# Rework of the AdaLN-FFN schedule: row gather with on-chip transpose, a three-pair PSUM ring, down-projection interleaved with gate/up, and a split tail for the last unit

A Trainium2 kernel in raw Bass, reviewed for correctness before it was run.

## The reference

~~~python
import numpy as np
import jax
import jax.numpy as jnp
def _softmax(x, axis=-1):
    return jax.nn.softmax(x, axis=axis)
def _gelu(x):
    return jax.nn.gelu(x, approximate=True)
def _silu(x):
    return jax.nn.silu(x)
def _sigmoid(x):
    return jax.nn.sigmoid(x)
def _layernorm(x, axis=-1, eps=1e-05):
    m = jnp.mean(x, axis=axis, keepdims=True)
    v = jnp.var(x, axis=axis, keepdims=True)
    return (x - m) / jnp.sqrt(v + eps)
def _scatter_add(tgt, idx, src, axis=0):
    return tgt.at[idx].add(src)
def _segment_sum(src, seg, n):
    return jax.ops.segment_sum(src, seg, n)
kernel_name = 'mk_adaln_ffn_d1_seqx_r8_c01dde'
def setup_inputs(seed: int=0):
    np.random.seed(seed)
    _w = jnp.asarray
    def _rec_inputs():
        import jax
        import jax.numpy as jnp
        _rk = jax.random.key(seed)
        x = -7.109e-05 + 0.9999 * jax.random.normal(jax.random.fold_in(_rk, 1), (32, 32, 256), jnp.float32)
        _lenS = 32 - jax.random.randint(jax.random.fold_in(_rk, 7), (32,), 0, max(1, 32 // 4) + 1, jnp.int32)
        _lenS2 = 32 - jax.random.randint(jax.random.fold_in(_rk, 8), (32,), 0, max(1, 32 // 4) + 1, jnp.int32)
        itok_B_1_198 = jax.random.randint(jax.random.fold_in(_rk, 11), (32,), 1, 199, jnp.int32)
        return (x, itok_B_1_198)
    x, itok_B_1_198 = _rec_inputs()
    def _L0_cond_setup():
        import jax, jax.numpy as jnp
        import numpy as np
        B, C, T = (128, 32, 256)
        S, D = (200, 32)
        key = jax.random.key(seed)
        k1, k2, k3 = jax.random.split(key, 3)
        x = jax.random.normal(k1, (B, C, T), dtype=jnp.float32)
        conditions = jax.random.randint(k2, (B,), 0, S, dtype=jnp.int64)
        weights = jax.random.normal(k3, (S, C, D), dtype=jnp.float32) / jnp.sqrt(jnp.float32(C))
        return {'x': x, 'conditions': conditions, 'weights': weights}
    _L0_cond_all = _L0_cond_setup()
    _L0_cond_in = {k: v for k, v in _L0_cond_all.items() if k in ('weights',)}
    del _L0_cond_all
    def _L0_ffn_setup():
        import jax, jax.numpy as jnp
        import numpy as np
        def _sparsify_2to4(h):
            B, S, I = h.shape
            g = h.reshape(B, S, I // 4, 4)
            a = jnp.abs(g)
            _, idx = jax.lax.top_k(a, 2)
            pos = jnp.arange(4)
            mask = (pos == idx[..., 0:1]) | (pos == idx[..., 1:2])
            return (g * mask.astype(g.dtype)).reshape(B, S, I)
        key = jax.random.key(seed)
        k1, k2, k3, k4 = jax.random.split(key, 4)
        B, S, H, I = (4, 256, 256, 1024)
        x = jax.random.normal(k1, (B, S, H), dtype=jnp.float32)
        w_gate = jax.random.normal(k2, (H, I), dtype=jnp.float32) / np.sqrt(H)
        w_up = jax.random.normal(k3, (H, I), dtype=jnp.float32) / np.sqrt(H)
        w_down = jax.random.normal(k4, (I, H), dtype=jnp.float32) / np.sqrt(I)
        return {'x': x, 'w_gate': w_gate, 'w_up': w_up, 'w_down': w_down}
    _L0_ffn_all = _L0_ffn_setup()
    _L0_ffn_in = {k: v for k, v in _L0_ffn_all.items() if k in ('w_gate', 'w_up', 'w_down')}
    del _L0_ffn_all
    return {'x': x, 'itok_B_1_198': itok_B_1_198, 'L0_cond_weights': _L0_cond_in['weights'], 'L0_ffn_w_gate': _L0_ffn_in['w_gate'], 'L0_ffn_w_up': _L0_ffn_in['w_up'], 'L0_ffn_w_down': _L0_ffn_in['w_down']}
def reference(x, itok_B_1_198, L0_cond_weights, L0_ffn_w_gate, L0_ffn_w_up, L0_ffn_w_down):
    import jax
    import jax.numpy as jnp
    def _L0_cond_ref(x, conditions, weights):
        import jax, jax.numpy as jnp
        import numpy as np
        B, C, T = (128, 32, 256)
        S, D = (200, 32)
        w = weights[conditions]
        return jnp.einsum('bct,bcd->bdt', x, w)
    def _L0_ffn_ref(x, w_gate, w_up, w_down):
        import jax, jax.numpy as jnp
        import numpy as np
        def _sparsify_2to4(h):
            B, S, I = h.shape
            g = h.reshape(B, S, I // 4, 4)
            a = jnp.abs(g)
            _, idx = jax.lax.top_k(a, 2)
            pos = jnp.arange(4)
            mask = (pos == idx[..., 0:1]) | (pos == idx[..., 1:2])
            return (g * mask.astype(g.dtype)).reshape(B, S, I)
        h = jax.nn.silu(jnp.einsum('bsh,hi->bsi', x, w_gate)) * jnp.einsum('bsh,hi->bsi', x, w_up)
        h_sparse = _sparsify_2to4(h)
        return jnp.einsum('bsi,ih->bsh', h_sparse, w_down)
    x = x + _L0_ffn_ref(_L0_cond_ref(x, itok_B_1_198, L0_cond_weights), L0_ffn_w_gate, L0_ffn_w_up, L0_ffn_w_down)
    return x
_drawn_inputs = setup_inputs
def setup_inputs(seed=0):
    import zlib
    import numpy as np
    out = dict(_drawn_inputs(seed))
    spreads = {}
    factors = {}
    for name, (base, spread) in spreads.items():
        noise = np.random.default_rng([zlib.crc32(name.encode()), seed]).standard_normal(out[name].shape)
        drawn = base * np.exp(spread * noise) if base else spread * noise
        out[name] = jnp.asarray(drawn.astype(out[name].dtype))
    for name, factor in factors.items():
        out[name] = (out[name] * factor).astype(out[name].dtype)
    return out
~~~

## The kernel before

This version passed the check below.

~~~python
import concourse.bass as bass
from concourse import mybir
from contextlib import ExitStack
def adaln_ffn(nc: bass.Bass, x: bass.AP, cond: bass.AP, cond_w: bass.AP, w_gate: bass.AP,
              w_up: bass.AP, w_down: bass.AP, out: bass.AP):
    f32 = mybir.dt.float32
    f32r = mybir.dt.float32r
    bf16 = mybir.dt.bfloat16
    i32 = mybir.dt.int32
    ALU = mybir.AluOpType
    ACT = mybir.ActivationFunctionType
    P = 128
    B, C, T = x.shape
    S, _, D = cond_w.shape
    I = w_gate.shape[1]
    NB = P // C
    NG = B // NB
    KT = T // P
    M = 4
    NQ = I // (M * P)
    NH = 2
    TH = B * D // NH
    GH = NG // NH
    UNITS = [(half, q) for half in range(NH) for q in range(NQ)]
    PAIRS = len(UNITS) * M
    RING = 4
    HI, LO = 0, 1
    x_v = x.rearrange("(g b) c t -> (b c) g t", b=NB)
    out_v = out.rearrange("(g b) c t -> (b c) g t", b=NB)
    gate_v = w_gate.rearrange("(k p) (q n) -> p k q n", p=P, q=NQ)
    up_v = w_up.rearrange("(k p) (q n) -> p k q n", p=P, q=NQ)
    down_v = w_down.rearrange("(q p j) h -> p q (j h)", q=NQ, j=M)
    table_v = cond_w.rearrange("s c d -> (s c) d")
    ctx = ExitStack()
    with ctx:
        def sb(name, shape, dt):
            return ctx.enter_context(nc.sbuf_tensor(name, shape, dt))
        def sem(name):
            return ctx.enter_context(nc.semaphore(name))
        x_sb = sb("x_sb", [P, NG, T], f32)
        cond_sb = sb("cond_sb", [P, B], i32)
        chan = sb("chan", [P, 1], f32)
        index = sb("index", [P, NG], i32)
        mix = sb("mix", [P, NG, D], f32)
        mix_diag = sb("mix_diag", [P, NG, NB, D], f32)
        raw_w = [sb("gate_raw", [P, NQ, KT, M * P], f32), sb("up_raw", [P, NQ, KT, M * P], f32)]
        down_raw = sb("down_raw", [P, NQ, M * T], f32)
        w_hl = [sb("gate_hl", [P, 2, NQ, KT, M, P], f32r), sb("up_hl", [P, 2, NQ, KT, M, P], f32r)]
        down_hl = sb("down_hl", [P, NQ, M, 2, T], f32r)
        y_hl = sb("y_hl", [P, 2, NH, KT, TH], f32r)
        silu = sb("silu", [P, 2, TH], f32)
        h = sb("h", [P, 2, M, TH], f32)
        a = sb("a", [P, M, TH], f32)
        wins = sb("wins", [P, 3, 2, TH], bf16)
        sums = sb("sums", [P, 2, 2, TH], bf16)
        count = sb("count", [P, 2, 2, TH], bf16)
        h_hl = sb("h_hl", [P, len(UNITS), 2, M, TH], f32r)
        bank = [ctx.enter_context(nc.psum_tensor(f"bank{i}", [P, TH], f32)) for i in range(2 * RING)]
        cond_in = sem("cond_in")
        x_in = [sem(f"x_in{i}") for i in range(NH)]
        w_in = [[sem(f"gate_in{q}") for q in range(NQ)], [sem(f"up_in{q}") for q in range(NQ)]]
        down_in = sem("down_in")
        chan_done = sem("chan_done")
        index_done = sem("index_done")
        mix_in = [sem(f"mix_in{g}") for g in range(NG)]
        zero_done = sem("zero_done")
        diag_done = sem("diag_done")
        mixed = sem("mixed")
        y_hi = sem("y_hi")
        y_lo = sem("y_lo")
        w_hi = sem("w_hi")
        w_lo = [sem(f"w_lo{q}") for q in range(NQ)]
        down_hi = sem("down_hi")
        down_lo = sem("down_lo")
        pair_done = sem("pair_done")
        silu_done = sem("silu_done")
        h_done = sem("h_done")
        abs_done = sem("abs_done")
        chain = sem("chain")
        masked = sem("masked")
        h_hi = sem("h_hi")
        h_lo = sem("h_lo")
        down_done = sem("down_done")
        out_done = sem("out_done")
        stored = sem("stored")
        block = ctx.enter_context(nc.Block())
        def gate_bank(n):
            return bank[2 * (n % RING)]
        def up_bank(n):
            return bank[2 * (n % RING) + 1]
        def y_bank(half, k):
            return bank[2 * (RING - 1) + k]
        def down_bank(g):
            return bank[g % (2 * RING)]
        W_ORDER = [(q, w) for q in range(NQ) for w in range(2)]
        @block.sync
        def _(sp):
            sp.dma_start(x_sb[:, 0:GH, :], x_v[:, 0:GH, :]).then_inc(x_in[0], 16)
            sp.dma_start(raw_w[1][:, 0], up_v[:, :, 0, :]).then_inc(w_in[1][0], 16)
            sp.dma_start(raw_w[0][:, 1], gate_v[:, :, 1, :]).then_inc(w_in[0][1], 16)
            sp.dma_start(x_sb[:, GH:NG, :], x_v[:, GH:NG, :]).then_inc(x_in[1], 16)
            sp.dma_start(down_raw[:], down_v).then_inc(down_in, 16)
            for g in range(NG):
                sp.wait_ge(out_done, g + 1)
                sp.dma_start(out_v[:, g, :], x_sb[:, g, :]).then_inc(stored, 16)
            sp.wait_ge(stored, 16 * NG)
        @block.gpsimd
        def _(pool):
            pool.iota(chan[:], pattern=[[0, 1]], base=0, channel_multiplier=1,
                      allow_small_or_imprecise_dtypes=True).then_inc(chan_done, 1)
            nc.gpsimd.memset(mix_diag[:], 0.0).then_inc(zero_done, 1)
            pool.wait_ge(index_done, 1)
            for g in range(NG):
                nc.gpsimd.indirect_dma_start(
                    out=mix[:, g, :], out_offset=None, in_=table_v,
                    in_offset=bass.IndirectOffsetOnAxis(ap=index[:, g:g + 1], axis=0),
                ).then_inc(mix_in[g], 16)
            for n, (q, w) in enumerate(W_ORDER):
                if q == 0:
                    continue
                pool.wait_ge(w_in[w][q], 16)
                pool.wait_ge(w_hi, n + 1)
                for k in range(KT):
                    last = nc.gpsimd.tensor_tensor(
                        w_hl[w][:, LO, q, k],
                        raw_w[w][:, q, k].rearrange("p (g j) -> p j g", j=M),
                        w_hl[w][:, HI, q, k].bitcast(f32), ALU.subtract)
                last.then_inc(w_lo[q], 1)
            for q in range(NQ):
                pool.wait_ge(down_hi, q + 1)
                nc.gpsimd.tensor_tensor(
                    down_hl[:, q, :, LO, :], down_raw[:, q].rearrange("p (j h) -> p j h", j=M),
                    down_hl[:, q, :, HI, :].bitcast(f32), ALU.subtract).then_inc(down_lo, 1)
        @block.scalar
        def _(act):
            act.dma_start(cond_sb[:], cond.partition_broadcast(P)).then_inc(cond_in, 16)
            act.dma_start(raw_w[0][:, 0], gate_v[:, :, 0, :]).then_inc(w_in[0][0], 16)
            act.dma_start(raw_w[1][:, 1], up_v[:, :, 1, :]).then_inc(w_in[1][1], 16)
            def high_weights(q, w):
                act.wait_ge(w_in[w][q], 16)
                for k in range(KT):
                    last = nc.scalar.activation(w_hl[w][:, HI, q, k],
                                                raw_w[w][:, q, k].rearrange("p (g j) -> p j g", j=M),
                                                ACT.Copy)
                last.then_inc(w_hi, 1)
            def high_y(half):
                for k in range(KT):
                    act.wait_ge(mixed, KT * half + k + 1)
                    nc.scalar.activation(y_hl[:, HI, half, k], y_bank(half, k)[:], ACT.Copy).then_inc(y_hi, 1)
            def high_down():
                act.wait_ge(down_in, 16)
                for q in range(NQ):
                    nc.scalar.activation(down_hl[:, q, :, HI, :],
                                         down_raw[:, q].rearrange("p (j h) -> p j h", j=M),
                                         ACT.Copy).then_inc(down_hi, 1)
            def gate_silu(n):
                act.wait_ge(pair_done, n + 1)
                if n >= 2:
                    act.wait_ge(h_done, n - 1)
                nc.scalar.activation(silu[:, n % 2], gate_bank(n)[:], ACT.Silu).then_inc(silu_done, 1)
            def absolute(u):
                act.wait_ge(h_done, M * (u + 1))
                if u >= 1:
                    act.wait_ge(masked, u)
                nc.scalar.activation(a[:], h[:, u % 2], ACT.Abs).then_inc(abs_done, 1)
            def high_h(u):
                act.wait_ge(masked, u + 1)
                nc.scalar.activation(h_hl[:, u, HI], h[:, u % 2], ACT.Copy).then_inc(h_hi, 1)
            high_weights(0, 0)
            high_y(0)
            high_weights(0, 1)
            high_weights(1, 0)
            high_weights(1, 1)
            high_y(1)
            for u in range(len(UNITS)):
                for j in range(M):
                    gate_silu(M * u + j)
                    if u >= 1 and j == M - 1:
                        high_h(u - 1)
                absolute(u)
                if u == 0:
                    high_down()
            high_h(len(UNITS) - 1)
        @block.vector
        def _(dve):
            steps = [0]
            def step(instruction):
                steps[0] += 1
                instruction.then_inc(chain, 1)
            def settle():
                dve.wait_ge(chain, steps[0])
            dve.wait_ge(chan_done, 1)
            dve.wait_ge(cond_in, 16)
            cond_v = cond_sb[:].rearrange("p (g b) -> p b g", b=NB)
            for b in range(NB):
                rows = slice(b * C, (b + 1) * C)
                step(nc.vector.tensor_scalar(index[rows, :], cond_v[rows, b, :], float(C), float(-b * C),
                                             ALU.mult, ALU.add))
            settle()
            nc.vector.tensor_scalar(index[:], index[:], chan[:], None, ALU.add).then_inc(index_done, 1)
            def diagonal(half):
                dve.wait_ge(zero_done, 1)
                tiles = slice(half * GH, (half + 1) * GH)
                for g in range(half * GH, (half + 1) * GH):
                    dve.wait_ge(mix_in[g], 16)
                for b in range(NB):
                    rows = slice(b * C, (b + 1) * C)
                    last = nc.vector.tensor_copy(mix_diag[rows, tiles, b, :], mix[rows, tiles, :])
                    last.then_inc(diag_done, 1)
            def low_weights(q, w):
                n = W_ORDER.index((q, w))
                dve.wait_ge(w_in[w][q], 16)
                dve.wait_ge(w_hi, n + 1)
                for k in range(KT):
                    last = nc.vector.tensor_tensor(
                        w_hl[w][:, LO, q, k],
                        raw_w[w][:, q, k].rearrange("p (g j) -> p j g", j=M),
                        w_hl[w][:, HI, q, k].bitcast(f32), ALU.subtract)
                last.then_inc(w_lo[q], 1)
            def low_y(half):
                for k in range(KT):
                    dve.wait_ge(mixed, KT * half + k + 1)
                    dve.wait_ge(y_hi, KT * half + k + 1)
                    nc.vector.tensor_tensor(y_hl[:, LO, half, k], y_bank(half, k)[:],
                                            y_hl[:, HI, half, k].bitcast(f32), ALU.subtract).then_inc(y_lo, 1)
            def product(n):
                u, j = divmod(n, M)
                if j == 0 and u >= 2:
                    dve.wait_ge(h_lo, u - 1)
                dve.wait_ge(silu_done, n + 1)
                nc.vector.tensor_tensor(h[:, u % 2, j], up_bank(n)[:], silu[:, n % 2],
                                        ALU.mult).then_inc(h_done, 1)
            def compare(u):
                dve.wait_ge(abs_done, u + 1)
                if u >= 1:
                    settle()
                step(nc.vector.tensor_tensor(wins[:, 0], a[:, 0:2], a[:, 2:4], ALU.is_ge))
                step(nc.vector.tensor_tensor(wins[:, 1], a[:, 0:2], a[:, 3:1:-1], ALU.is_ge))
                step(nc.vector.tensor_tensor(wins[:, 2], a[:, 0::2], a[:, 1::2], ALU.is_ge))
            def tally(u):
                settle()
                step(nc.vector.tensor_tensor(sums[:, 0], wins[:, 0], wins[:, 1], ALU.add))
                step(nc.vector.tensor_tensor(sums[:, 1], wins[:, 1], wins[:, 0, ::-1], ALU.add))
                settle()
                if u >= 1:
                    dve.wait_ge(masked, u)
                step(nc.vector.tensor_tensor(count[:, 0], sums[:, :, 0], wins[:, 2], ALU.add))
                step(nc.vector.tensor_tensor(count[:, 1], sums[:, :, 1], wins[:, 2], ALU.subtract))
            def mask(u):
                settle()
                hu = h[:, u % 2]
                for j, (cnt, op, bound) in enumerate([(count[:, 0, 0], ALU.is_ge, 2.0),
                                                      (count[:, 1, 0], ALU.is_ge, 1.0),
                                                      (count[:, 1, 1], ALU.is_le, 0.0),
                                                      (count[:, 0, 1], ALU.is_le, 1.0)]):
                    last = nc.vector.scalar_tensor_tensor(hu[:, j], cnt, bound, hu[:, j], op, ALU.mult)
                    if j < M - 1:
                        step(last)
                last.then_inc(masked, 1)
            def low_h(u):
                dve.wait_ge(masked, u + 1)
                dve.wait_ge(h_hi, u + 1)
                nc.vector.tensor_tensor(h_hl[:, u, LO], h[:, u % 2], h_hl[:, u, HI].bitcast(f32),
                                        ALU.subtract).then_inc(h_lo, 1)
            def output(g):
                dve.wait_ge(down_done, g + 1)
                step(nc.vector.tensor_tensor(x_sb[:, g, :], down_bank(g)[:, T:2 * T], x_sb[:, g, :], ALU.add))
                settle()
                nc.vector.tensor_tensor(x_sb[:, g, :], down_bank(g)[:, 0:T], x_sb[:, g, :],
                                        ALU.add).then_inc(out_done, 1)
            diagonal(0)
            low_weights(0, 0)
            low_y(0)
            low_weights(0, 1)
            diagonal(1)
            low_y(1)
            for u in range(len(UNITS) + 1):
                stages = [compare, tally, mask, low_h]
                for j in range(M):
                    if u < len(UNITS):
                        product(M * u + j)
                    if u >= 1:
                        stages[j](u - 1)
            for g in range(NG):
                output(g)
        @block.tensor
        def _(pe):
            def mixing(half):
                pe.wait_ge(x_in[half], 16)
                if half > 0:
                    pe.wait_ge(y_lo, KT * half)
                pe.wait_ge(diag_done, NB * (half + 1))
                for k in range(KT):
                    for i in range(GH):
                        g = half * GH + i
                        last = nc.tensor.matmul(y_bank(half, k)[:, i * P:(i + 1) * P],
                                                x_sb[:, g, k * P:(k + 1) * P],
                                                mix_diag[:, g].rearrange("p b d -> p (b d)"),
                                                start=True, stop=True)
                    last.then_inc(mixed, 1)
            def split_product(dst, stationary, moving):
                terms = [(HI, HI), (HI, LO), (LO, HI)]
                for k in range(KT):
                    for t, (s, m) in enumerate(terms):
                        last = nc.tensor.matmul(dst, stationary(s, k), moving(m, k),
                                                start=(k == 0 and t == 0), stop=(k == KT - 1 and t == 2))
                return last
            def gate_up(n):
                u, j = divmod(n, M)
                half, q = UNITS[u]
                if n >= RING:
                    pe.wait_ge(h_done, n - RING + 1)
                elif n == RING - 1:
                    pe.wait_ge(y_lo, KT * NH)
                if j == 0:
                    pe.wait_ge(y_lo, KT * (half + 1))
                for w, dst in ((0, gate_bank(n)), (1, up_bank(n))):
                    if n == 0 or (j == 0 and half == 0):
                        pe.wait_ge(w_lo[q], w + 1)
                        pe.wait_ge(w_hi, W_ORDER.index((q, w)) + 1)
                    last = split_product(dst[:], lambda s, k: w_hl[w][:, s, q, k, j],
                                         lambda m, k: y_hl[:, m, half, k])
                last.then_inc(pair_done, 1)
            def down(g, qs):
                half, i = divmod(g, GH)
                tokens = slice(i * P, (i + 1) * P)
                for q in qs:
                    u = half * NQ + q
                    pe.wait_ge(h_lo, u + 1)
                    for j in range(M):
                        first, end = q == 0 and j == 0, q == NQ - 1 and j == M - 1
                        nc.tensor.matmul(down_bank(g)[:], h_hl[:, u, HI, j, tokens],
                                         down_hl[:, q, j].rearrange("p s h -> p (s h)"),
                                         start=first, stop=end, skip_group_check=True)
                        last = nc.tensor.matmul(down_bank(g)[:, 0:T], h_hl[:, u, LO, j, tokens],
                                                down_hl[:, q, j, HI], start=False, stop=end,
                                                skip_group_check=True)
                if qs[-1] == NQ - 1:
                    last.then_inc(down_done, 1)
            mixing(0)
            for n in range(PAIRS):
                if n == 2:
                    mixing(1)
                gate_up(n)
            pe.wait_ge(down_lo, NQ)
            for g in range(GH):
                if g == 0:
                    pe.wait_ge(h_done, PAIRS - 2)
                down(g, range(NQ))
            pe.wait_ge(h_done, PAIRS)
            for q in range(NQ):
                for g in range(GH, NG):
                    down(g, [q])
_INS = ["x", "itok_B_1_198", "L0_cond_weights", "L0_ffn_w_gate", "L0_ffn_w_up", "L0_ffn_w_down"]
def kernel(**inputs):
    import numpy as _np
    import concourse.bacc as _bacc
    from concourse import mybir as _mybir
    from concourse.bass_utils import run_bass_kernel_spmd as _run
    nc = _bacc.Bacc("TRN2", target_bir_lowering=False, num_devices=1)
    arrays, args = {}, []
    for name in _INS:
        array = _np.ascontiguousarray(inputs[name])
        arrays[f"in_{name}"] = array
        args.append(nc.dram_tensor(f"in_{name}", array.shape, _mybir.dt.from_np(array.dtype),
                                   kind="ExternalInput").ap())
    out = nc.dram_tensor("out", inputs["x"].shape, _mybir.dt.float32, kind="ExternalOutput").ap()
    adaln_ffn(nc, *args, out)
    result = _run(nc, [arrays], core_ids=[0])
    return result.results[0]["out"]
~~~

## The change

The change shortens the critical path at both ends of the kernel. One indirect DMA now gathers each batch's whole 32x32 condition matrix, and a VectorE transpose spreads it into the block-diagonal operand, using parts of `h` and `a` that are still idle as scratch. The gate/up ring shrinks to three bank pairs, so two banks serve the mixing step and then the first-half down-projections, which are interleaved with the last gate/up pairs. The last unit is masked in two token halves and multiplied directly in fp32, so the outputs can start earlier, and dummy matmuls warm the PE clock at the start.

~~~diff
--- before.py
+++ after.py
@@ -22,48 +22,53 @@
     TH = B * D // NH
     GH = NG // NH
     UNITS = [(half, q) for half in range(NH) for q in range(NQ)]
     PAIRS = len(UNITS) * M
-    RING = 4
+    RING = 3
+    BANKS = 8
+    WARM = 14
+    DOWN_AFTER = {11: [0], 13: [1], 14: [2], 15: [3]}
+    LAST = len(UNITS) - 1
+    TB = TH // 2
     HI, LO = 0, 1
     x_v = x.rearrange("(g b) c t -> (b c) g t", b=NB)
     out_v = out.rearrange("(g b) c t -> (b c) g t", b=NB)
     gate_v = w_gate.rearrange("(k p) (q n) -> p k q n", p=P, q=NQ)
     up_v = w_up.rearrange("(k p) (q n) -> p k q n", p=P, q=NQ)
     down_v = w_down.rearrange("(q p j) h -> p q (j h)", q=NQ, j=M)
-    table_v = cond_w.rearrange("s c d -> (s c) d")
+    table_v = cond_w.rearrange("s c d -> s (c d)")
     ctx = ExitStack()
     with ctx:
         def sb(name, shape, dt):
             return ctx.enter_context(nc.sbuf_tensor(name, shape, dt))
         def sem(name):
             return ctx.enter_context(nc.semaphore(name))
         x_sb = sb("x_sb", [P, NG, T], f32)
-        cond_sb = sb("cond_sb", [P, B], i32)
-        chan = sb("chan", [P, 1], f32)
-        index = sb("index", [P, NG], i32)
-        mix = sb("mix", [P, NG, D], f32)
-        mix_diag = sb("mix_diag", [P, NG, NB, D], f32)
+        cond_sb = sb("cond_sb", [B, 1], i32)
         raw_w = [sb("gate_raw", [P, NQ, KT, M * P], f32), sb("up_raw", [P, NQ, KT, M * P], f32)]
         down_raw = sb("down_raw", [P, NQ, M * T], f32)
         w_hl = [sb("gate_hl", [P, 2, NQ, KT, M, P], f32r), sb("up_hl", [P, 2, NQ, KT, M, P], f32r)]
         down_hl = sb("down_hl", [P, NQ, M, 2, T], f32r)
         y_hl = sb("y_hl", [P, 2, NH, KT, TH], f32r)
-        silu = sb("silu", [P, 2, TH], f32)
+        warm = sb("warm", [P, TH], bf16)
+        silu = sb("silu", [P, 3, TH], f32)
         h = sb("h", [P, 2, M, TH], f32)
-        a = sb("a", [P, M, TH], f32)
+        a = sb("a", [P, 2, M, TH], f32)
+        mix_row = h[0:B, 1, 0:2].rearrange("b m t -> b (m t)")
+        mix_c = h[0:C, 1, 2:4].rearrange("c m t -> c (m t)").rearrange("c (d b) -> c d b", b=B)
+        mix_diag = a[:, 1, 0:2].rearrange("p m t -> p (m t)").rearrange(
+            "p (g b d) -> p g b d", g=NG, b=NB)
         wins = sb("wins", [P, 3, 2, TH], bf16)
         sums = sb("sums", [P, 2, 2, TH], bf16)
         count = sb("count", [P, 2, 2, TH], bf16)
-        h_hl = sb("h_hl", [P, len(UNITS), 2, M, TH], f32r)
-        bank = [ctx.enter_context(nc.psum_tensor(f"bank{i}", [P, TH], f32)) for i in range(2 * RING)]
+        h_hl = sb("h_hl", [P, LAST, 2, M, TH], f32r)
+        bank = [ctx.enter_context(nc.psum_tensor(f"bank{i}", [P, TH], f32)) for i in range(BANKS)]
         cond_in = sem("cond_in")
         x_in = [sem(f"x_in{i}") for i in range(NH)]
         w_in = [[sem(f"gate_in{q}") for q in range(NQ)], [sem(f"up_in{q}") for q in range(NQ)]]
         down_in = sem("down_in")
-        chan_done = sem("chan_done")
-        index_done = sem("index_done")
-        mix_in = [sem(f"mix_in{g}") for g in range(NG)]
+        gather_sent = sem("gather_sent")
+        mix_in = sem("mix_in")
         zero_done = sem("zero_done")
         diag_done = sem("diag_done")
         mixed = sem("mixed")
         y_hi = sem("y_hi")
@@ -81,41 +86,42 @@
         h_hi = sem("h_hi")
         h_lo = sem("h_lo")
         down_done = sem("down_done")
         out_done = sem("out_done")
+        warm_zero = sem("warm_zero")
         stored = sem("stored")
         block = ctx.enter_context(nc.Block())
         def gate_bank(n):
             return bank[2 * (n % RING)]
         def up_bank(n):
             return bank[2 * (n % RING) + 1]
-        def y_bank(half, k):
-            return bank[2 * (RING - 1) + k]
+        def y_bank(k):
+            return bank[2 * RING + k]
         def down_bank(g):
-            return bank[g % (2 * RING)]
+            return bank[2 * RING + g % 2] if g < GH + 2 else bank[2 * ((PAIRS - 3) % RING) + g % 2]
         W_ORDER = [(q, w) for q in range(NQ) for w in range(2)]
         @block.sync
         def _(sp):
+            sp.dma_start(cond_sb[:], cond.rearrange("(b one) -> b one", one=1)).then_inc(cond_in, 16)
             sp.dma_start(x_sb[:, 0:GH, :], x_v[:, 0:GH, :]).then_inc(x_in[0], 16)
-            sp.dma_start(raw_w[1][:, 0], up_v[:, :, 0, :]).then_inc(w_in[1][0], 16)
+            sp.wait_ge(gather_sent, 1)
             sp.dma_start(raw_w[0][:, 1], gate_v[:, :, 1, :]).then_inc(w_in[0][1], 16)
+            sp.dma_start(raw_w[1][:, 1], up_v[:, :, 1, :]).then_inc(w_in[1][1], 16)
             sp.dma_start(x_sb[:, GH:NG, :], x_v[:, GH:NG, :]).then_inc(x_in[1], 16)
             sp.dma_start(down_raw[:], down_v).then_inc(down_in, 16)
             for g in range(NG):
                 sp.wait_ge(out_done, g + 1)
                 sp.dma_start(out_v[:, g, :], x_sb[:, g, :]).then_inc(stored, 16)
             sp.wait_ge(stored, 16 * NG)
         @block.gpsimd
         def _(pool):
-            pool.iota(chan[:], pattern=[[0, 1]], base=0, channel_multiplier=1,
-                      allow_small_or_imprecise_dtypes=True).then_inc(chan_done, 1)
-            nc.gpsimd.memset(mix_diag[:], 0.0).then_inc(zero_done, 1)
-            pool.wait_ge(index_done, 1)
-            for g in range(NG):
-                nc.gpsimd.indirect_dma_start(
-                    out=mix[:, g, :], out_offset=None, in_=table_v,
-                    in_offset=bass.IndirectOffsetOnAxis(ap=index[:, g:g + 1], axis=0),
-                ).then_inc(mix_in[g], 16)
+            nc.gpsimd.memset(warm[:], 0.0).then_inc(warm_zero, 1)
+            pool.wait_ge(cond_in, 16)
+            nc.gpsimd.indirect_dma_start(
+                out=mix_row, out_offset=None, in_=table_v,
+                in_offset=bass.IndirectOffsetOnAxis(ap=cond_sb[:], axis=0),
+                engine_sem=gather_sent,
+            ).then_inc(mix_in, 16)
             for n, (q, w) in enumerate(W_ORDER):
                 if q == 0:
                     continue
                 pool.wait_ge(w_in[w][q], 16)
@@ -132,11 +138,11 @@
                     down_hl[:, q, :, LO, :], down_raw[:, q].rearrange("p (j h) -> p j h", j=M),
                     down_hl[:, q, :, HI, :].bitcast(f32), ALU.subtract).then_inc(down_lo, 1)
         @block.scalar
         def _(act):
-            act.dma_start(cond_sb[:], cond.partition_broadcast(P)).then_inc(cond_in, 16)
             act.dma_start(raw_w[0][:, 0], gate_v[:, :, 0, :]).then_inc(w_in[0][0], 16)
-            act.dma_start(raw_w[1][:, 1], up_v[:, :, 1, :]).then_inc(w_in[1][1], 16)
+            act.wait_ge(gather_sent, 1)
+            act.dma_start(raw_w[1][:, 0], up_v[:, :, 0, :]).then_inc(w_in[1][0], 16)
             def high_weights(q, w):
                 act.wait_ge(w_in[w][q], 16)
                 for k in range(KT):
                     last = nc.scalar.activation(w_hl[w][:, HI, q, k],
@@ -145,68 +151,64 @@
                 last.then_inc(w_hi, 1)
             def high_y(half):
                 for k in range(KT):
                     act.wait_ge(mixed, KT * half + k + 1)
-                    nc.scalar.activation(y_hl[:, HI, half, k], y_bank(half, k)[:], ACT.Copy).then_inc(y_hi, 1)
+                    nc.scalar.activation(y_hl[:, HI, half, k], y_bank(k)[:], ACT.Copy).then_inc(y_hi, 1)
             def high_down():
                 act.wait_ge(down_in, 16)
                 for q in range(NQ):
                     nc.scalar.activation(down_hl[:, q, :, HI, :],
                                          down_raw[:, q].rearrange("p (j h) -> p j h", j=M),
                                          ACT.Copy).then_inc(down_hi, 1)
             def gate_silu(n):
                 act.wait_ge(pair_done, n + 1)
-                if n >= 2:
-                    act.wait_ge(h_done, n - 1)
-                nc.scalar.activation(silu[:, n % 2], gate_bank(n)[:], ACT.Silu).then_inc(silu_done, 1)
-            def absolute(u):
-                act.wait_ge(h_done, M * (u + 1))
-                if u >= 1:
-                    act.wait_ge(masked, u)
-                nc.scalar.activation(a[:], h[:, u % 2], ACT.Abs).then_inc(abs_done, 1)
+                if n >= 3:
+                    act.wait_ge(h_done, n - 2)
+                nc.scalar.activation(silu[:, n % 3], gate_bank(n)[:], ACT.Silu).then_inc(silu_done, 1)
+            def absolute(n):
+                u, j = divmod(n, M)
+                act.wait_ge(h_done, n + 1)
+                if j == 0 and u >= 2:
+                    act.wait_ge(masked, u - 1)
+                nc.scalar.activation(a[:, u % 2, j], h[:, u % 2, j], ACT.Abs).then_inc(abs_done, 1)
             def high_h(u):
                 act.wait_ge(masked, u + 1)
                 nc.scalar.activation(h_hl[:, u, HI], h[:, u % 2], ACT.Copy).then_inc(h_hi, 1)
             high_weights(0, 0)
             high_y(0)
             high_weights(0, 1)
-            high_weights(1, 0)
-            high_weights(1, 1)
-            high_y(1)
-            for u in range(len(UNITS)):
-                for j in range(M):
-                    gate_silu(M * u + j)
-                    if u >= 1 and j == M - 1:
-                        high_h(u - 1)
-                absolute(u)
-                if u == 0:
+            for n in range(PAIRS):
+                u, j = divmod(n, M)
+                gate_silu(n)
+                if n >= 1:
+                    absolute(n - 1)
+                if n == 0:
+                    high_weights(1, 0)
+                    high_y(1)
+                elif n == 1:
+                    high_weights(1, 1)
+                elif n == 4:
                     high_down()
-            high_h(len(UNITS) - 1)
+                if u >= 1 and j == M - 1:
+                    high_h(u - 1)
+            absolute(PAIRS - 1)
         @block.vector
         def _(dve):
             steps = [0]
             def step(instruction):
                 steps[0] += 1
                 instruction.then_inc(chain, 1)
             def settle():
                 dve.wait_ge(chain, steps[0])
-            dve.wait_ge(chan_done, 1)
-            dve.wait_ge(cond_in, 16)
-            cond_v = cond_sb[:].rearrange("p (g b) -> p b g", b=NB)
-            for b in range(NB):
-                rows = slice(b * C, (b + 1) * C)
-                step(nc.vector.tensor_scalar(index[rows, :], cond_v[rows, b, :], float(C), float(-b * C),
-                                             ALU.mult, ALU.add))
-            settle()
-            nc.vector.tensor_scalar(index[:], index[:], chan[:], None, ALU.add).then_inc(index_done, 1)
-            def diagonal(half):
+            def diagonal():
+                nc.vector.memset(mix_diag, 0.0).then_inc(zero_done, 1)
+                dve.wait_ge(mix_in, 16)
+                step(nc.vector.transpose(mix_c, mix_row.rearrange("b (c d) -> b d c", c=C)))
+                settle()
                 dve.wait_ge(zero_done, 1)
-                tiles = slice(half * GH, (half + 1) * GH)
-                for g in range(half * GH, (half + 1) * GH):
-                    dve.wait_ge(mix_in[g], 16)
                 for b in range(NB):
-                    rows = slice(b * C, (b + 1) * C)
-                    last = nc.vector.tensor_copy(mix_diag[rows, tiles, b, :], mix[rows, tiles, :])
+                    last = nc.vector.tensor_copy(mix_diag[b * C:(b + 1) * C, :, b, :],
+                                                 mix_c[:, :, b::NB].rearrange("c d g -> c g d"))
                     last.then_inc(diag_done, 1)
             def low_weights(q, w):
                 n = W_ORDER.index((q, w))
                 dve.wait_ge(w_in[w][q], 16)
@@ -220,41 +222,41 @@
             def low_y(half):
                 for k in range(KT):
                     dve.wait_ge(mixed, KT * half + k + 1)
                     dve.wait_ge(y_hi, KT * half + k + 1)
-                    nc.vector.tensor_tensor(y_hl[:, LO, half, k], y_bank(half, k)[:],
+                    nc.vector.tensor_tensor(y_hl[:, LO, half, k], y_bank(k)[:],
                                             y_hl[:, HI, half, k].bitcast(f32), ALU.subtract).then_inc(y_lo, 1)
             def product(n):
                 u, j = divmod(n, M)
                 if j == 0 and u >= 2:
                     dve.wait_ge(h_lo, u - 1)
                 dve.wait_ge(silu_done, n + 1)
-                nc.vector.tensor_tensor(h[:, u % 2, j], up_bank(n)[:], silu[:, n % 2],
+                nc.vector.tensor_tensor(h[:, u % 2, j], up_bank(n)[:], silu[:, n % 3],
                                         ALU.mult).then_inc(h_done, 1)
-            def compare(u):
-                dve.wait_ge(abs_done, u + 1)
+            def compare(u, t):
+                dve.wait_ge(abs_done, M * (u + 1))
                 if u >= 1:
                     settle()
-                step(nc.vector.tensor_tensor(wins[:, 0], a[:, 0:2], a[:, 2:4], ALU.is_ge))
-                step(nc.vector.tensor_tensor(wins[:, 1], a[:, 0:2], a[:, 3:1:-1], ALU.is_ge))
-                step(nc.vector.tensor_tensor(wins[:, 2], a[:, 0::2], a[:, 1::2], ALU.is_ge))
-            def tally(u):
-                settle()
-                step(nc.vector.tensor_tensor(sums[:, 0], wins[:, 0], wins[:, 1], ALU.add))
-                step(nc.vector.tensor_tensor(sums[:, 1], wins[:, 1], wins[:, 0, ::-1], ALU.add))
+                au = a[:, u % 2, :, t]
+                step(nc.vector.tensor_tensor(wins[:, 0, :, t], au[:, 0:2], au[:, 2:4], ALU.is_ge))
+                step(nc.vector.tensor_tensor(wins[:, 1, :, t], au[:, 0:2], au[:, 3:1:-1], ALU.is_ge))
+                step(nc.vector.tensor_tensor(wins[:, 2, :, t], au[:, 0::2], au[:, 1::2], ALU.is_ge))
+            def tally(u, t):
+                settle()
+                step(nc.vector.tensor_tensor(sums[:, 0, :, t], wins[:, 0, :, t], wins[:, 1, :, t], ALU.add))
+                step(nc.vector.tensor_tensor(sums[:, 1, :, t], wins[:, 1, :, t], wins[:, 0, ::-1, t], ALU.add))
                 settle()
                 if u >= 1:
                     dve.wait_ge(masked, u)
-                step(nc.vector.tensor_tensor(count[:, 0], sums[:, :, 0], wins[:, 2], ALU.add))
-                step(nc.vector.tensor_tensor(count[:, 1], sums[:, :, 1], wins[:, 2], ALU.subtract))
-            def mask(u):
-                settle()
-                hu = h[:, u % 2]
-                for j, (cnt, op, bound) in enumerate([(count[:, 0, 0], ALU.is_ge, 2.0),
-                                                      (count[:, 1, 0], ALU.is_ge, 1.0),
-                                                      (count[:, 1, 1], ALU.is_le, 0.0),
-                                                      (count[:, 0, 1], ALU.is_le, 1.0)]):
-                    last = nc.vector.scalar_tensor_tensor(hu[:, j], cnt, bound, hu[:, j], op, ALU.mult)
+                step(nc.vector.tensor_tensor(count[:, 0, :, t], sums[:, :, 0, t], wins[:, 2, :, t], ALU.add))
+                step(nc.vector.tensor_tensor(count[:, 1, :, t], sums[:, :, 1, t], wins[:, 2, :, t], ALU.subtract))
+            def mask(u, t):
+                settle()
+                for j, (which, op, bound) in enumerate([((0, 0), ALU.is_ge, 2.0), ((1, 0), ALU.is_ge, 1.0),
+                                                        ((1, 1), ALU.is_le, 0.0), ((0, 1), ALU.is_le, 1.0)]):
+                    hj = h[:, u % 2, j, t]
+                    last = nc.vector.scalar_tensor_tensor(hj, count[:, which[0], which[1], t], bound, hj,
+                                                          op, ALU.mult)
                     if j < M - 1:
                         step(last)
                 last.then_inc(masked, 1)
             def low_h(u):
@@ -267,34 +269,43 @@
                 step(nc.vector.tensor_tensor(x_sb[:, g, :], down_bank(g)[:, T:2 * T], x_sb[:, g, :], ALU.add))
                 settle()
                 nc.vector.tensor_tensor(x_sb[:, g, :], down_bank(g)[:, 0:T], x_sb[:, g, :],
                                         ALU.add).then_inc(out_done, 1)
-            diagonal(0)
             low_weights(0, 0)
+            diagonal()
             low_y(0)
             low_weights(0, 1)
-            diagonal(1)
-            low_y(1)
-            for u in range(len(UNITS) + 1):
-                stages = [compare, tally, mask, low_h]
-                for j in range(M):
-                    if u < len(UNITS):
-                        product(M * u + j)
-                    if u >= 1:
-                        stages[j](u - 1)
-            for g in range(NG):
+            whole = slice(0, TH)
+            for n in range(PAIRS):
+                u, j = divmod(n, M)
+                product(n)
+                if n == 1:
+                    low_y(1)
+                if u >= 1:
+                    [compare, tally, mask, lambda u, t: low_h(u)][j](u - 1, whole)
+            for t in range(0, TH, TB):
+                for stage in (compare, tally, mask):
+                    stage(LAST, slice(t, t + TB))
+                if t == 0:
+                    output(0)
+                    output(1)
+            for g in range(2, NG):
                 output(g)
         @block.tensor
         def _(pe):
+            def warm_up():
+                pe.wait_ge(warm_zero, 1)
+                for _ in range(WARM):
+                    nc.tensor.matmul(bank[0][:], warm[:, 0:P], warm[:], start=True, stop=True)
             def mixing(half):
                 pe.wait_ge(x_in[half], 16)
                 if half > 0:
                     pe.wait_ge(y_lo, KT * half)
-                pe.wait_ge(diag_done, NB * (half + 1))
+                pe.wait_ge(diag_done, NB)
                 for k in range(KT):
                     for i in range(GH):
                         g = half * GH + i
-                        last = nc.tensor.matmul(y_bank(half, k)[:, i * P:(i + 1) * P],
+                        last = nc.tensor.matmul(y_bank(k)[:, i * P:(i + 1) * P],
                                                 x_sb[:, g, k * P:(k + 1) * P],
                                                 mix_diag[:, g].rearrange("p b d -> p (b d)"),
                                                 start=True, stop=True)
                     last.then_inc(mixed, 1)
@@ -309,10 +320,8 @@
                 u, j = divmod(n, M)
                 half, q = UNITS[u]
                 if n >= RING:
                     pe.wait_ge(h_done, n - RING + 1)
-                elif n == RING - 1:
-                    pe.wait_ge(y_lo, KT * NH)
                 if j == 0:
                     pe.wait_ge(y_lo, KT * (half + 1))
                 for w, dst in ((0, gate_bank(n)), (1, up_bank(n))):
                     if n == 0 or (j == 0 and half == 0):
@@ -325,32 +334,46 @@
                 half, i = divmod(g, GH)
                 tokens = slice(i * P, (i + 1) * P)
                 for q in qs:
                     u = half * NQ + q
-                    pe.wait_ge(h_lo, u + 1)
+                    if u < LAST:
+                        pe.wait_ge(h_lo, u + 1)
+                    else:
+                        pe.wait_ge(masked, LAST + i * P // TB + 1)
                     for j in range(M):
                         first, end = q == 0 and j == 0, q == NQ - 1 and j == M - 1
+                        if u == LAST:
+                            last = nc.tensor.matmul(down_bank(g)[:, 0:T], h[:, u % 2, j, tokens],
+                                                    down_raw[:, q, j * T:(j + 1) * T], start=False, stop=end,
+                                                    skip_group_check=True)
+                            continue
                         nc.tensor.matmul(down_bank(g)[:], h_hl[:, u, HI, j, tokens],
                                          down_hl[:, q, j].rearrange("p s h -> p (s h)"),
                                          start=first, stop=end, skip_group_check=True)
                         last = nc.tensor.matmul(down_bank(g)[:, 0:T], h_hl[:, u, LO, j, tokens],
                                                 down_hl[:, q, j, HI], start=False, stop=end,
                                                 skip_group_check=True)
                 if qs[-1] == NQ - 1:
                     last.then_inc(down_done, 1)
+            warm_up()
             mixing(0)
             for n in range(PAIRS):
-                if n == 2:
+                if n == 1:
                     mixing(1)
                 gate_up(n)
-            pe.wait_ge(down_lo, NQ)
-            for g in range(GH):
-                if g == 0:
-                    pe.wait_ge(h_done, PAIRS - 2)
-                down(g, range(NQ))
-            pe.wait_ge(h_done, PAIRS)
+                for g in DOWN_AFTER.get(n, []):
+                    if g == 0:
+                        pe.wait_ge(down_lo, NQ)
+                        pe.wait_ge(y_lo, KT * NH)
+                    elif g >= 2:
+                        pe.wait_ge(out_done, g - 1)
+                    down(g, range(NQ))
             for q in range(NQ):
                 for g in range(GH, NG):
+                    if q == 0 and g < GH + 2:
+                        pe.wait_ge(out_done, g - 1)
+                    elif q == 0:
+                        pe.wait_ge(h_done, PAIRS - 2)
                     down(g, [q])
 _INS = ["x", "itok_B_1_198", "L0_cond_weights", "L0_ffn_w_gate", "L0_ffn_w_up", "L0_ffn_w_down"]
 def kernel(**inputs):
     import numpy as _np
~~~

## The check

The check is the build for the chip, then a run in the instruction-level simulator with its race detector on. The run must end, and the outputs must be finite and agree with the reference within bounds. The ways it can end:

A. it passes
B. a data race: two accesses to the same memory (SBUF, PSUM or DRAM) that nothing orders, a PSUM bank conflict among them
C. a semaphore race: a wait that different increments can meet, or an increment or clear that is not ordered with a wait and can change what the wait sees
D. deadlock or hang: instructions wait on each other for ever, whether the build finds the cycle, the simulator stops, or the run times out
E. NaN or inf turns up in an output or on the way
F. wrong values: finite, but they differ from the reference by more than the check allows
G. a read of memory that was never written or still holds another tile's data, or an access out of bounds
H. the build refuses the kernel: no space, an operand or instruction that the hardware rules do not allow, or a check of the builder such as low-precision accumulation
I. the chip stops the program with an error

## The review, before the run

The constants are NQ=2, M=4, PAIRS=16, GH=4, LAST=3, TB=256 and RING=3. Banks 0–5 form the ring. Banks 6 and 7 serve `y_bank` and `down_bank(0..5)`.

**Highest risk: the PE waits placed between gate/up pairs.** `DOWN_AFTER = {11: [0], 13: [1], 14: [2], 15: [3]}` runs `down(g)` right after `gate_up(n)`.
- g=0 (n=11) needs `h_lo` 2, from `low_h(1)` in VectorE trip 11. That trip needs only `gate_up(11)`, so it is reachable. `y_lo` 4 frees banks 6 and 7.
- g=1 (n=13) uses bank 7 and already satisfied waits, so it is reachable.
- g=2 (n=14) reuses bank 6, so PE executes `pe.wait_ge(out_done, g - 1)`, which is `out_done >= 1`. Only `output(0)` can supply that increment.

VectorE calls `output(0)` inside `if t == 0:`, after the whole `for n in range(PAIRS)` loop and the first-half compare/tally/mask of unit 3. That loop contains `product(15)`, which waits for `silu_done >= 16`. ScalarE's `gate_silu(15)` waits for `pair_done >= 16`. The sixteenth `pair_done` comes from `gate_up(15)`, which PE issues only after `down(2)`.

The cycle is:
- PE, after pair 14, waits for `out_done` 1.
- VectorE, at `product(15)`, waits for `silu_done` 16.
- ScalarE, at `gate_silu(15)`, waits for `pair_done` 16, and the count stands at 15.
- PE has not reached `gate_up(15)`.

SP also waits for `out_done` 1. No other instruction increments `out_done`, and each engine's stream is in program order. The bank reuse does need this wait, but the supply sits behind its own consumer. No timing avoids it.

**Checked and found safe up to that point:**
- Ring: `h_done >= n - 2` frees both banks of pair n-3, since product n-3 follows silu n-3. The three `silu` slots use the same wait.
- `y_bank`: `mixing(1)` waits for `y_lo` 2, which follows `y_hi`, so both readers are finished.
- `mix_row` and `mix_c` in `h[:, 1]`: the transpose is settled on `chain`. `product(4..7)` follows `diag_done` through PE, `pair_done` and `silu_done`.
- `mix_diag` in `a[:, 1]`: `absolute(4)` follows `high_y(1)`, which waited for `mixed` 4, after PE's last read. The memset is ordered by `zero_done`. Four `diag_done` increments meet `NB`.
- `a` reuse: `masked >= u - 1` covers `compare(u - 2)`.
- `abs_done`: one increment per pair, and `compare` waits for `M * (u + 1)`.
- `masked`: units 0–2 give 1 to 3, and the halves give 4 and 5, matching `LAST + i * P // TB + 1`.
- `down_bank(6)` and `down_bank(7)` take banks 2 and 3, pair 13's banks, and `h_done` 14 frees them.
- Gather layout: `mix_c[c, d, b]` with `b::NB` selects batch `g*NB + b`, matching `x_v`.
- SBUF: about 197 KiB per partition, under the roughly 208 KiB usable that the Trainium skill's SBUF page gives.
- Numerics: unit 3 uses raw fp32 `h` and `down_raw`, and the group's start flag stays on q=0, j=0.

**Smaller doubts.** `engine_sem=gather_sent` and the strided three-dimensional `nc.vector.transpose` depend on builder support the code does not show. A refusal there would come first. The cross-quadrant `tensor_copy` has a single SBUF input, so the two-input quadrant hazard does not apply.

The place deserving least trust is the `out_done` wait at n=14, set against the position of `output(0)` in the VectorE stream.

A 2%, B 2%, C 1%, D 89%, E 0%, F 1%, G 1%, H 4%, I 0%.

Forecast: D.

## The result

The version deadlocked.

~~~text
DeadlockException: Deadlock detected!
simulate(): machine quiescent with 6 timeline(s) still parked — deadlock:
  core 0 I-200: parked on SemWait { wait: SyncWait { sync_type: semaphore, id: 120, ant_name: Some("pair_done"), wait_mode: sem_ge_imm, wait_value: Some(16), wait_reg: None }, receive_overhead_ns: 4 }
  core 0 I-327: parked on SemWait { wait: SyncWait { sync_type: semaphore, id: 121, ant_name: Some("silu_done"), wait_mode: sem_ge_imm, wait_value: Some(16), wait_reg: None }, receive_overhead_ns: 7 }
  core 0 I-329: parked on DeviceAcquire { device: Engine { engine: DVE, component: WAIT_STAGE }, role: OTHER, parts: DeviceParts { mask: 65535, mode: 0 } }
  core 0 I-60: parked on SemWait { wait: SyncWait { sync_type: semaphore, id: 129, ant_name: Some("out_done"), wait_mode: sem_ge_imm, wait_value: Some(1), wait_reg: None }, receive_overhead_ns: 0 }
  core 0 I-678: parked on SemWait { wait: SyncWait { sync_type: semaphore, id: 129, ant_name: Some("out_done"), wait_mode: sem_ge_imm, wait_value: Some(1), wait_reg: None }, receive_overhead_ns: 12 }
  core 0 I-802: parked on SemWait { wait: SyncWait { sync_type: semaphore, id: 96, ant_name: Some("barrier_Pool_Activation_PE_DVE_SP_gather"), wait_mode: sem_ge_imm, wait_value: Some(4), wait_reg: None }, receive_overhead_ns: 8 }
  Core 0: PE waits for DVE, DVE waits for ACT, ACT waits for PE.
  Core 0: PE is stuck at I-678 (EventSemaphore, just before kernel.py:349): out_done (Sem129) is 0 and must be >= 1. DVE I-351 (TensorTensor, kernel.py:271) would add 1, but comes 17 instructions after I-327, where DVE is stuck; 7 more instructions would add to it.
  Core 0: DVE is stuck at I-327 (TensorTensor, kernel.py:233): silu_done (Sem121) is 15 and must be >= 16. ACT I-201 (Activation, kernel.py:166) would add 1, but comes 1 instruction after I-200, where ACT is stuck.
  Core 0: ACT is stuck at I-200 (EventSemaphore, just before kernel.py:166): pair_done (Sem120) is 15 and must be >= 16. PE I-708 (Matmult, kernel.py:316) would add 1, but comes 28 instructions after I-678, where PE is stuck.
  Core 0: SP is stuck at I-60 (DMACopy, kernel.py:113): out_done (Sem129) is 0 and must be >= 1. DVE I-351 (TensorTensor, kernel.py:271) would add 1, but comes 17 instructions after I-327, where DVE is stuck; 7 more instructions would add to it.
[cut]
~~~

## The repair

A later version passed the same check. Against the failing version:

~~~diff
--- before.py
+++ after.py
@@ -26,7 +26,7 @@
     RING = 3
     BANKS = 8
     WARM = 14
-    DOWN_AFTER = {11: [0], 13: [1], 14: [2], 15: [3]}
+    DOWN_AFTER = {11: [0], 13: [1], 15: [2, 3]}
     LAST = len(UNITS) - 1
     TB = TH // 2
     HI, LO = 0, 1
@@ -280,15 +280,18 @@
                 product(n)
                 if n == 1:
                     low_y(1)
+                if n == PAIRS - 1:
+                    output(0)
+                    output(1)
                 if u >= 1:
                     [compare, tally, mask, lambda u, t: low_h(u)][j](u - 1, whole)
             for t in range(0, TH, TB):
                 for stage in (compare, tally, mask):
                     stage(LAST, slice(t, t + TB))
                 if t == 0:
-                    output(0)
-                    output(1)
-            for g in range(2, NG):
+                    output(2)
+                    output(3)
+            for g in range(GH, NG):
                 output(g)
         @block.tensor
         def _(pe):
~~~

## Which parts matter

Each of these was run through the same check:

- only the part of the repair at lines 29 to 29 (from `DOWN_AFTER = {11: [0], 13: [1], 14: [2], 15: [3]}`) of the failing version: passed the check
- only the part of the repair at lines 283 to 283 (from `if u >= 1:`) of the failing version: deadlocked, as before
- only the part of the repair at lines 289 to 291 (from `output(0)`) of the failing version: deadlocked, as before

## Why

The fault is in the order of three engine streams, set by `DOWN_AFTER = {11: [0], 13: [1], 14: [2], 15: [3]}` on the PE side and by where VectorE calls `output(0)`.

Code order for each engine:
- **PE:** `gate_up(14)`, then `down(2)` behind `pe.wait_ge(out_done, g - 1)`, which asks for `out_done` 1, then `gate_up(15)`.
- **ScalarE:** `gate_silu(15)` waits for `pair_done` 16.
- **VectorE:** `product(15)` waits for `silu_done` 16. Only later, in the `for t in range(0, TH, TB):` loop under `if t == 0:`, does it call `output(0)`, the first call in the stream that adds to `out_done`.

`gate_up(0)` to `gate_up(14)` bring `pair_done` to 15, and `silu_done` also reaches 15. PE then stops at `out_done` 1, so `gate_up(15)` is never issued. ScalarE stays at `gate_silu(15)`, VectorE stays at `product(15)`, and `output(0)` stays behind it. The tool prints this cycle: "PE waits for DVE, DVE waits for ACT, ACT waits for PE."

The counts agree:
- The missing `pair_done` increment "comes 28 instructions after I-678". `down(2)` has 2 values of q × 4 of j × 2 = 16 matmuls, and `gate_up(15)` has 2 × 2 × 3 = 12. Together they make 28, so the stuck wait is the one in the trip n=14.
- The tool says one VectorE instruction would add to `out_done` and "7 more instructions would add to it". That makes eight, one for each of the NG=8 outputs.

SP, waiting for `out_done` 1 before its first store, is held by the cycle and is no part of it.

The wait itself is needed. `down(0)` and `down(2)` share bank 6, and `output(0)` must read that bank before it is written again.

The repair line that removes the fault is `DOWN_AFTER = {11: [0], 13: [1], 15: [2, 3]}`. Run alone, it passed. PE now issues `gate_up(15)` before the wait. ScalarE and VectorE finish pair 15, and VectorE goes on to `output(0)` and `output(1)`. On the PE side those wait for `down_done` 1 and 2, given by `down(0)` after pair 11 and `down(1)` after pair 13. The bank guard is unchanged, so this is a cure and not a way round the check.

The other two parts each deadlocked alone. The one at line 283 calls `output(0)` and `output(1)` under `if n == PAIRS - 1:`, but after `product(n)`, so they still stand behind `product(15)`. The one at lines 289 to 291 only changes which outputs are called in the tail, later still.

These parts do not remove the fault. They move outputs 0 and 1 ahead of the last unit's masking. Whether that saves time is not shown. Lines 289 to 291 together with line 29 but without line 283 were not run. By the code, `output(2)` would then be the first supplier of `out_done` and would wait for `down_done` 3, which `down(2)` holds back, so a second deadlock is expected.

The log is cut after SP's line. It gives no explanation of the parked barrier wait I-802, which the cycle does not need.

## On a chip

The same hang is to be expected on a chip, since the cycle is made of semaphore waits in the kernel's own engine streams and no timing can satisfy them. The Trainium skill's page on debugging hangs names an unsatisfiable set of semaphore waits as a usual cause of a kernel-level hang, which the runtime reports as `NRT_TIMEOUT` or as status 1204. No run on a chip is shown.

## The review in hindsight

The forecast was right, and the tool printed the review's cycle with the same semaphores and awaited values: `out_done` 0 for 1, `silu_done` 15 for 16, `pair_done` 15 for 16. The deciding step was to take the new wait in `down(2)` at n=14 and ask where its only supplier stands in VectorE's stream: "Only `output(0)` can supply that increment." From there it followed `product(15)` and `gate_silu(15)` back to the `gate_up(15)` that PE had not reached.

It also separated the reachable waits at n=11 and n=13 from the unreachable one at n=14, and said that bank reuse truly needs the wait. The run of the one-line repair confirms the first: the n=11 and n=13 entries stayed, and it passed. It kept the wait, so it does not test whether the wait is needed; that rests on the code.

The review left open whether the builder would take `engine_sem=gather_sent` and the strided transpose. The same one-line run, which keeps both, passed the build and the simulator. No real flaw shows.

## What to carry to other kernels

When work that waits on a late stage is interleaved into an earlier loop, find the instruction that brings the semaphore to the awaited value and its place in its own engine's stream. Then follow every wait ahead of that instruction back to the waiting engine. If one of them needs something the waiting engine issues only after its wait, the kernel deadlocks whatever the timing. A wait that correctly guards bank reuse can still stand too early: here, moving the guarded work behind the last `gate_up` and keeping the guard passed the check.
